# A change to a kernel

A Trainium2 kernel in raw Bass. Each change is traced through the code before it is run; then its result is given, and at the end why.

## The inputs

The reference program's inputs, by name, type and shape:

~~~text
x: float32 [32, 64, 512]
ctx_4096: float32 [32, 64, 512]
L0_xattn_Wq: float32 [64, 64]
L0_xattn_bq: float32 [64]
L0_xattn_Wk: float32 [64, 64]
L0_xattn_bk: float32 [64]
L0_xattn_Wv: float32 [64, 64]
L0_xattn_bv: float32 [64]
L0_xattn_Wo: float32 [64, 64]
L0_xattn_bo: float32 [64]
L0_ffn_W_gate: float32 [512, 8]
L0_ffn_b_gate: float32 [8]
L0_ffn_W_e: float32 [8, 512, 512]
L0_ffn_b_e: float32 [8, 512]
L1_xattn_Wq: float32 [512, 512]
L1_xattn_Wk: float32 [512, 128]
L1_xattn_Wv: float32 [512, 128]
L1_xattn_Wo: float32 [512, 512]
L1_ffn_w_gate: float32 [1376, 512]
L1_ffn_b_gate: float32 [1376]
L1_ffn_w_up: float32 [1376, 512]
L1_ffn_b_up: float32 [1376]
L1_ffn_w_down: float32 [512, 1376]
L1_ffn_b_down: float32 [512]
~~~

## The kernel

This version passes the check below. Parts that the changes do not touch are left out, as marked.

~~~python
import concourse.bass as bass
from concourse import mybir
from contextlib import ExitStack
F32 = mybir.dt.float32
F32R = mybir.dt.float32r
BF16 = mybir.dt.bfloat16
I32 = mybir.dt.int32
U32 = mybir.dt.uint32
ALU = mybir.AluOpType
ACT = mybir.ActivationFunctionType
AX = mybir.AxisListType
P = 128
BATCH, SEQ, DIM = 32, 64, 512
TILES = BATCH * SEQ // P
KD = DIM // P
# ... lines 16 to 19 left out
EXPERTS = 8
# ... lines 21 to 23 left out
KVH, GROUP, HD = 8, 4, 16
SCALE1 = HD ** -0.5
INTER = 1376
NI = -(-INTER // P)
TG = 4
def after(eng, *counts, tick):
    for n, (sem, value) in enumerate(counts):
        if not isinstance(value, int):
            eng.wait_ge(sem, value)
            if n == len(counts) - 1 or eng.engine == mybir.EngineType.SP:
                eng.sem_inc(tick, 1)
        elif value > 0:
            eng.wait_ge(sem, value)
def slot_full(t, par):
    return 16 * (t // 2 + 1) if isinstance(t, int) else t * 8 + (16 - 8 * par)
def upto(t, tiles):
    return min(t, tiles) if isinstance(t, int) else t
def pipelined(eng, tiles, stages):
    last_lag = max(lag for _, lag in stages)
    first = last_lag + 2 + last_lag % 2
    until = first + (tiles - first) // 2 * 2
    def peeled(s):
        for stage, lag in stages:
            if 0 <= s - lag < tiles:
                stage(s - lag, (s - lag) % 2)
    for s in range(first):
        peeled(s)
    with eng.Fori(first // 2, until // 2) as i:
        for odd in range(2):
            for stage, lag in stages:
                stage(2 * i + (odd - lag), (odd - lag) % 2)
    for s in range(until, tiles + last_lag):
        peeled(s)
class Ctx:
# ... lines 58 to 60 left out
    def sb(self, name, shape, dt=F32):
        return self.stack.enter_context(self.nc.sbuf_tensor(self.prefix + name, shape, dt))
    def pb(self, name):
        return self.stack.enter_context(self.nc.psum_tensor(self.prefix + name, [P, 512], F32))
# ... lines 65 to 79 left out
def layer0_phase(nc, shared, a):
    with ExitStack() as stack:
        c = Ctx(nc, stack, "a_")
        sb, pb, sem = c.sb, c.pb, c.sem
# ... lines 84 to 87 left out
        ident = sb("ident", [P, P])
        ctx_in, x_in, x_res, xn, xn2 = (sb(n, [P, 2, DIM]) for n in ("ctx_in", "x_in", "x_res", "xn", "xn2"))
        qT, kT, score, probT, attn, xT = (sb(n, [P, 2, DIM]) for n in ("qT", "kT", "score", "probT", "attn", "xT"))
# ... lines 91 to 95 left out
        smax = sb("smax", [P, 2, 8])
        rsum = sb("rsum", [P, 2, 2, 4, 1])
# ... lines 98 to 104 left out
        before, ones = sb("before", [P, P], BF16), sb("ones", [P, P], BF16)
# ... lines 106 to 115 left out
        pkq, pv, ps, pt, py, pr = (pb(n) for n in ("pkq", "pv", "ps", "pt", "py", "pr"))
        po = stack.enter_context(nc.psum_tensor("a_po", [P, 2, 512], F32))
        N_CONST = 13
        consts_loaded, zeroed, ident0, made_const = sem("consts_loaded"), sem("zeroed"), sem("ident0"), sem("made_const")
        ctx_loaded = [sem(f"ctx_loaded{i}") for i in range(2)]
# ... lines 121 to 126 left out
        k_made, k_kept, q_made, q_kept = sem("k_made"), sem("k_kept"), sem("q_made"), sem("q_kept")
        v_made, v_kept, s_made, s_shifted, exp_done = sem("v_made"), sem("v_kept"), sem("s_made"), sem("s_shifted"), sem("exp_done")
        pt_made, pt_kept, o_made, o_kept = sem("pt_made"), sem("pt_kept"), sem("o_made"), sem("o_kept")
        y_made, x1_ready, xn_ready, xn2_ready = sem("y_made"), sem("x1_ready"), sem("xn_ready"), sem("xn2_ready")
        xt_made, xt_kept, l_made, both_ready = sem("xt_made"), sem("xt_kept"), sem("l_made"), sem("both_ready")
        r_made, at_ready, count_made, pad_ready, padded = sem("r_made"), sem("at_ready"), sem("count_made"), sem("pad_ready"), sem("padded")
        norm_step, norm2_step, max_step, sum_step = sem("norm_step"), sem("norm2_step"), sem("max_step"), sem("sum_step")
        mv_ready, mv2_ready, rs_step, rs2_step, rs_ready, rs2_ready = (sem(n) for n in ("mv_ready", "mv2_ready", "rs_step", "rs2_step", "rs_ready", "rs2_ready"))
        choose_step, place_step, table_step = sem("choose_step"), sem("place_step"), sem("table_step")
        sp_tick, act_tick, pool_tick, pe_tick, dve_tick = (sem(e + "_tick") for e in ("sp", "act", "pool", "pe", "dve"))
# ... lines 137 to 143 left out
        def _(sp):
# ... lines 145 to 159 left out
            def load_ctx(t, p):
                after(sp, (v_made, t - 1), tick=sp_tick)
                sp.dma_start(ctx_in[:, p, :], c_v[t, :, :]).then_inc(ctx_loaded[p], 16)
            def load_x(t, p):
                after(sp, (xn_ready, t - 1), tick=sp_tick)
                sp.dma_start(x_in[:, p, :], x_v[t, :, :]).then_inc(x_loaded[p], 16)
            def load_weights(t, p):
                after(sp, (w_lo, t - 1), tick=sp_tick)
                sp.dma_start(wstage[:, p, :].rearrange("p (k h) -> p k h", k=2), w_v[:, bass.ds(2 * t, 2), :]).then_inc(w_loaded[p], 16)
            def load_residual(t, p):
                after(sp, (xn2_ready, t - 1), (x1_stored[p], slot_full(t, p) - 16), tick=sp_tick)
                sp.dma_start(x_res[:, p, :], x_v[t, :, :]).then_inc(res_loaded[p], 16)
# ... lines 172 to 178 stand in the diff
                sp.dma_start(shared["xs"][bass.ds(row, P), :], zero_rows[:, :]).then_inc(padded, 16)
            sp.wait_ge(padded, 16 * EXPERTS)
            for i in range(2):
                sp.wait_ge(x1_stored[i], 8 * TILES)
        @block.gpsimd
        def _(pool):
            for buf in (wk, wv, wq, wo):
                pool.memset(buf[:, :], 0.0).then_inc(zeroed, 1)
# ... lines 187 to 196 left out
            pool.memset(ident[:, :], 0.0).then_inc(ident0, 1)
# ... lines 198 to 218 left out
            def low_part(t, p):
                after(pool, (w_hi, t + 1), tick=pool_tick)
                dst = bass.ds(1024 * t, 1024)
                pool.tensor_tensor(shared["w_lo"][:, dst], wstage[:, p, :], shared["w_hi"][:, dst].bitcast(F32), ALU.subtract).then_inc(w_lo, 1)
# ... lines 223 to 228 left out
            for i in range(2):
                pool.wait_ge(scattered[i], 16 * TILES)
        @block.scalar
        def _(act):
            act.wait_ge(consts_loaded, loaded_consts[0])
            act.wait_ge(made_const, N_CONST)
            def keep_v(t, p):
                after(act, (v_made, t + 1), (o_made, t - 1), tick=act_tick)
                act.activation(v[:, p, :, 0:LH], pv[:, :].rearrange("p (h l) -> p h l", h=H0), ACT.Identity, bias=bv[:, 0:1]).then_inc(v_kept, 1)
            def norm_x(t, p):
# ... lines 239 to 243 left out
            def exponent(t, p):
                after(act, (s_shifted, t + 1), tick=act_tick)
                act.activation(score[:, p, :], score[:, p, :], ACT.Exp, scale=SCALE0).then_inc(exp_done, 1)
            def keep_probT(t, p):
                after(act, (pt_made, t + 1), (o_made, t - 1), tick=act_tick)
                act.activation(probT[:, p, :], pt[:, :], ACT.Copy).then_inc(pt_kept, 1)
            def keep_xT(t, p):
                after(act, (xt_made, t + 1), (l_made, t - 1), tick=act_tick)
                act.activation(xT[:, p, :], pt[:, :], ACT.Copy).then_inc(xt_kept, 1)
            def high_part(t, p):
                after(act, (w_loaded[p], slot_full(t, p)), tick=act_tick)
                act.activation(shared["w_hi"][:, bass.ds(1024 * t, 1024)], wstage[:, p, :], ACT.Copy).then_inc(w_hi, 1)
            pipelined(act, TILES, [(keep_xT, 4), (keep_probT, 2), (keep_v, 1), (norm_x, 0), (norm_x1, 3), (exponent, 1), (high_part, 1)])
        @block.tensor
        def _(pe):
            pe.wait_ge(consts_loaded, loaded_consts[0])
            pe.wait_ge(made_const, N_CONST)
            def make_k(t, p):
                after(pe, (ctx_loaded[p], slot_full(t, p)), (q_kept, t), tick=pe_tick)
                for j in range(4):
                    mm = pe.matmul(pkq[:, P * j:P * j + P], ctx_in[:, p, P * j:P * j + P], wk[:, :], start=True, stop=True)
                mm.then_inc(k_made, 1)
            def make_v(t, p):
                after(pe, (v_kept, t), tick=pe_tick)
                pe.matmul(pv[:, :], wv[:, :], ctx_in[:, p, :], start=True, stop=True).then_inc(v_made, 1)
            def make_q(t, p):
                after(pe, (xn_ready, t + 1), (k_kept, t + 1), tick=pe_tick)
                for j in range(4):
                    mm = pe.matmul(pkq[:, P * j:P * j + P], xn[:, p, P * j:P * j + P], wq[:, :], start=True, stop=True)
                mm.then_inc(q_made, 1)
            def make_scores(t, p):
                after(pe, (q_kept, t + 1), (s_shifted, t), tick=pe_tick)
                for j in range(4):
                    for b in range(2):
                        for r in range(2):
                            rows, cols = slice(64 * r, 64 * r + 64), slice(P * j + 64 * b, P * j + 64 * b + 64)
                            mm = pe.matmul(ps[rows, cols], qT[rows, p, cols], kT[rows, p, cols], start=True, stop=True)
                mm.then_inc(s_made, 1)
            def transpose_probs(t, p):
                after(pe, (exp_done, t + 1), (xt_kept, t - 1), tick=pe_tick)
                for j in range(4):
                    mm = pe.transpose(pt[:, P * j:P * j + P], score[:, p, P * j:P * j + P], ident[:, :])
                mm.then_inc(pt_made, 1)
            def make_attn(t, p):
                after(pe, (pt_kept, t + 1), (v_kept, t + 1), (o_kept, t), tick=pe_tick)
                for h in range(H0):
                    for b in range(2):
                        rows = slice(64 * b, 64 * b + 64)
                        mm = pe.matmul(po[rows, h // 4, 65 * (h % 4):65 * (h % 4) + 65], probT[rows, p, 64 * h:64 * h + 64],
                                       v[rows, p, h, :], start=True, stop=True)
                mm.then_inc(o_made, 1)
            def project(t, p):
                after(pe, (o_kept, t + 1), (x1_ready, t), tick=pe_tick)
                pe.matmul(py[:, :], wo[:, :], attn[:, p, :], start=True, stop=True).then_inc(y_made, 1)
            def transpose_x(t, p):
                after(pe, (xn2_ready, t + 1), (pt_kept, upto(t + 2, TILES)), tick=pe_tick)
                for j in range(4):
                    mm = pe.transpose(pt[:, P * j:P * j + P], xn2[:, p, P * j:P * j + P], ident[:, :])
                mm.then_inc(xt_made, 1)
            def make_logits(t, p):
                after(pe, (xt_kept, t + 1), (place_step, 5 * t - 4), tick=pe_tick)
                for j in range(4):
                    mm = pe.matmul(pr[:, 0:8], xT[:, p, P * j:P * j + P], wg[:, j, :], start=j == 0, stop=j == 3)
                mm.then_inc(l_made, 1)
            def make_rank(t, p):
# ... lines 309 to 315 stand in the diff
        def _(dve):
            dve.wait_ge(consts_loaded, loaded_consts[0])
            dve.wait_ge(made_const, N_CONST)
            def sum_x(t, p):
                after(dve, (x_loaded[p], slot_full(t, p)), tick=dve_tick)
                dve.bn_stats(stats[:, p, :], x_in[:, p, :]).then_inc(norm_step, 1)
            def average_x(t, p):
                after(dve, (norm_step, t + 1), (rs_ready, t - 1), tick=dve_tick)
# ... lines 324 to 326 left out
            def keep_k(t, p):
                after(dve, (k_made, t + 1), (s_made, t - 1), tick=dve_tick)
                dve.tensor_tensor(by_chunk(kT[:, p, :]), by_chunk(pkq[:, :]), bk4, ALU.add).then_inc(k_kept, 1)
            def keep_q(t, p):
                after(dve, (q_made, t + 1), (s_made, t - 1), tick=dve_tick)
                dve.tensor_tensor(by_chunk(qT[:, p, :]), by_chunk(pkq[:, :]), bq4, ALU.add).then_inc(q_kept, 1)
            bk4, bq4 = (b[:, :, :].rearrange("p (x a) o -> p x (a o)", x=1).to_broadcast([P, 4, P]) for b in (bk, bq))
            def max_scores(t, p):
                after(dve, (s_made, t + 1), tick=dve_tick)
                dve.tensor_reduce(smax[:, p, :], ps[:, :].rearrange("p (g e) -> p g e", g=8), AX.X, ALU.max).then_inc(max_step, 1)
            def shift_scores(t, p):
                after(dve, (pt_made, t - 1), (max_step, t + 1), tick=dve_tick)
                peak = smax[:, p, :].rearrange("p (g x) -> p g x", x=1).to_broadcast([P, 8, 64])
                dve.tensor_tensor(score[:, p, :].rearrange("p (g e) -> p g e", g=8), ps[:, :].rearrange("p (g e) -> p g e", g=8), peak, ALU.subtract).then_inc(s_shifted, 1)
            def heads():
                return po[:, :, 0:260].rearrange("p b (h l) -> p b h l", h=4)
            def invert_sums(t, p):
                after(dve, (o_made, t + 1), tick=dve_tick)
                dve.reciprocal(rsum[:, p, :, :], heads()[:, :, :, 64:65]).then_inc(sum_step, 1)
            def keep_attn(t, p):
                after(dve, (y_made, t - 1), (sum_step, t + 1), tick=dve_tick)
                dve.tensor_tensor(attn[:, p, :].rearrange("p (b h l) -> p b h l", b=2, h=4), heads()[:, :, :, 0:64],
                                  rsum[:, p, :, :].to_broadcast([P, 2, 4, 64]), ALU.mult).then_inc(o_kept, 1)
            def add_residual(t, p):
                after(dve, (y_made, t + 1), (res_loaded[p], slot_full(t, p)), tick=dve_tick)
                dve.scalar_tensor_tensor(x_res[:, p, :], py[:, :], bo[:, 0:1], x_res[:, p, :], ALU.add, ALU.add).then_inc(x1_ready, 1)
            def sum_x1(t, p):
                after(dve, (x1_ready, t + 1), tick=dve_tick)
                dve.bn_stats(stats2[:, p, :], x_res[:, p, :]).then_inc(norm2_step, 1)
            def average_x1(t, p):
                after(dve, (norm2_step, t + 1), (rs2_ready, t - 1), tick=dve_tick)
                dve.bn_aggr(mv2[:, p, :], stats2[:, p, :]).then_inc(mv2_ready, 1)
            def add_gate_bias(t, p):
                after(dve, (l_made, t + 1), tick=dve_tick)
                dve.tensor_tensor(logit[:, p, :], pr[:, 0:8], bg[:, :], ALU.add).then_inc(choose_step, 1)
            def sort_logits(t, p):
                after(dve, (choose_step, 4 * t + 1), tick=dve_tick)
                dve.max(top8[:, p, :], logit[:, p, :]).then_inc(choose_step, 1)
            def find_experts(t, p):
                after(dve, (choose_step, 4 * t + 2), tick=dve_tick)
                dve.max_index(chosen[:, p, :], top8[:, p, :], logit[:, p, :]).then_inc(choose_step, 1)
            def mark_experts(t, p):
# ... lines 369 to 371 left out
            def add_marks(t, p):
                after(dve, (choose_step, 4 * t + 4), (r_made, t), tick=dve_tick)
                dve.tensor_tensor(both[:, p, :], hot_kept[:, t, 0, :], hot_kept[:, t, 1, :], ALU.add).then_inc(both_ready, 1)
            def add_region(t, p):
# ... lines 376 to 378 left out
            def pick_ranks(t, p):
                after(dve, (place_step, 5 * t + 2), tick=dve_tick)
                dve.tensor_copy(seenb[:, :], seen[:, :]).then_inc(place_step, 1)
                dve.tensor_tensor(picked[:, p, :, :], hot_kept[:, t, :, :], rank[:, p, :].rearrange("p (x e) -> p x e", x=1).to_broadcast([P, 2, 8]), ALU.mult).then_inc(place_step, 1)
            def sum_ranks(t, p):
                after(dve, (place_step, 5 * t + 4), tick=dve_tick)
                dve.tensor_reduce(at_kept[:, t, :], picked[:, p, :, :], AX.X, ALU.add).then_inc(place_step, 1)
# ... lines 386 to 392 stand in the diff
                ins.then_inc(table_step, 1)
                dve.wait_ge(table_step, steps[0])
            def spread(ap, rows):
                return ap.rearrange("p (x e) -> p x e", x=1).to_broadcast([P, rows, 8])
            def each(ap, n):
                return ap.rearrange("p (e x) -> p e x", x=1).to_broadcast([P, ap.shape[1], n])
            dve.wait_ge(count_made, 1)
# ... lines 400 to 403 left out
            then(dve.tensor_reduce(nblk[:, :], over[:, :, :], AX.X, ALU.add))
            then(dve.tensor_tensor(lower[:, :, :], below[:, :, :], spread(nblk[:, :], 8), ALU.mult))
            then(dve.tensor_reduce(start[:, :], lower[:, :, :], AX.X, ALU.add))
# ... lines 407 to 428 left out
def expert_phase(nc, shared, b_e):
    with ExitStack() as stack:
        c = Ctx(nc, stack, "b_")
        sb, pb, sem = c.sb, c.pb, c.sem
        bias, ident = sb("bias", [P, EXPERTS * DIM]), sb("ident", [P, P])
        rows, biased, result = sb("rows", [P, 2, DIM]), sb("biased", [P, 2, DIM]), sb("result", [P, 2, DIM])
        rowsT_hi, rowsT_lo = sb("rowsT_hi", [P, 2, DIM], F32R), sb("rowsT_lo", [P, 2, DIM], F32R)
        pt, py = [pb(f"pt{i}") for i in range(2)], [pb(f"py{i}") for i in range(2)]
# ... lines 437 to 440 left out
        sp_tick, act_tick, pe_tick, dve_tick = (sem(e + "_tick") for e in ("sp", "act", "pe", "dve"))
# ... lines 442 to 446 left out
        def _(sp):
            def load(b, p):
                row = sp.value_load(table[0:1, 0, bass.ds(b, 1)], min_val=0, max_val=EXPERTS * REGION - P)
                after(sp, (t_made, b - 1), tick=sp_tick)
                sp.dma_start(rows[:, p, :], shared["xs"][bass.ds(row, P), :]).then_inc(rows_loaded[p], 16)
# ... lines 452 to 463 left out
        def _(pe):
            pe.wait_ge(ident_made, 1)
            def transpose_rows(b, p):
                after(pe, (rows_loaded[p], slot_full(b, p)), (lo_kept, b - 1), tick=pe_tick)
                for k in range(KD):
                    mm = pe.transpose(pt[p][:, P * k:P * k + P], rows[:, p, P * k:P * k + P], ident[:, :])
                mm.then_inc(t_made, 1)
            def multiply(b, p):
                at = pe.value_load(table[0:1, 1, bass.ds(b, 1)], min_val=0, max_val=(EXPERTS - 1) * DIM)
                after(pe, (hi_kept, b + 1), (lo_kept, b + 1), (biased_made, b - 1), tick=pe_tick)
                for k in range(KD):
                    hi, lo = rowsT_hi[:, p, P * k:P * k + P], rowsT_lo[:, p, P * k:P * k + P]
                    cols = bass.ds(at * KD + k * DIM, DIM)
                    pe.matmul(py[p][:, :], hi, w_hi[:, cols], start=k == 0, stop=False)
                    pe.matmul(py[p][:, :], hi, w_lo[:, cols], start=False, stop=False)
                    mm = pe.matmul(py[p][:, :], lo, w_hi[:, cols], start=False, stop=k == KD - 1)
                mm.then_inc(y_made, 1)
            pipelined(pe, BLOCKS, [(transpose_rows, 0), (multiply, 1)])
        @block.scalar
        def _(act):
            def keep_high(b, p):
                after(act, (t_made, b + 1), (y_made, b - 1), tick=act_tick)
                act.activation(rowsT_hi[:, p, :], pt[p][:, :], ACT.Copy).then_inc(hi_kept, 1)
# ... lines 487 to 491 left out
        def _(dve):
            dve.wait_ge(bias_loaded, 16)
            def keep_low(b, p):
                after(dve, (hi_kept, b + 1), (y_made, b - 1), tick=dve_tick)
                dve.tensor_tensor(rowsT_lo[:, p, :], pt[p][:, :], rowsT_hi[:, p, :].bitcast(F32), ALU.subtract).then_inc(lo_kept, 1)
            def add_bias(b, p):
                at = dve.value_load(table[0:1, 1, bass.ds(b, 1)], min_val=0, max_val=(EXPERTS - 1) * DIM)
                after(dve, (y_made, b + 1), (result_made, b - 1), tick=dve_tick)
                dve.tensor_tensor(biased[:, p, :], py[p][:, :], bias[:, bass.ds(at, DIM)], ALU.add).then_inc(biased_made, 1)
            pipelined(dve, BLOCKS, [(keep_low, 0), (add_bias, 1)])
GUC = 2 * KD * INTER // TILES
def layer1_phase(nc, shared, a):
    with ExitStack() as stack:
        c = Ctx(nc, stack, "c_")
        sb, pb, sem = c.sb, c.pb, c.sem
        proj_hi, proj_lo = sb("proj_hi", [P, 2, KD * DIM], F32R), sb("proj_lo", [P, 2, KD * DIM], F32R)
# ... lines 508 to 514 stand in the diff
        score, probT = sb("score", [P, 2, DIM]), sb("probT", [P, 2, DIM])
        smax, rsum = sb("smax", [P, 2, KVH]), sb("rsum", [P, 2, 2, KVH, 1])
        stats, mv, rstd = sb("stats", [P, 2, 6]), sb("mv", [P, 2, 2]), sb("rstd", [P, 2, 2])
        n_out, stats3, mv3, rstd3 = sb("n_out", [P, 2, DIM]), sb("stats3", [P, 2, 6]), sb("mv3", [P, 2, 2]), sb("rstd3", [P, 2, 2])
        ps, pt, po = ([pb(f"{n}{i}") for i in range(2)] for n in ("ps", "pt", "po"))
# ... lines 520 to 529 stand in the diff
        proj_loaded = [sem(f"proj_loaded{i}") for i in range(4)]
        x1_loaded, ctx_loaded, y_loaded, gu_loaded, x2_stored, x2_loaded, x3_stored = (
            [sem(f"{n}{i}") for i in range(2)] for n in ("x1_loaded", "ctx_loaded", "y_loaded", "gu_loaded", "x2_stored", "x2_loaded", "x3_stored"))
        sp_tick, act_tick, pool_tick, pe_tick, dve_tick = (sem(e + "_tick") for e in ("sp", "act", "pool", "pe", "dve"))
        N_CONST = 6
        stack.callback(c.clear)
        block = stack.enter_context(nc.Block())
        wq_v = a["Wq"].rearrange("(k p) n -> p k n", p=P)
        wo_v = a["Wo"].rearrange("(k p) n -> p k n", p=P)
        @block.sync
        def _(sp):
# ... lines 541 to 548 left out
            def load_x1(t, p):
                after(sp, (xn_ready, t - 1), (x2_stored[p], slot_full(t, p) - 16), tick=sp_tick)
                sp.dma_start(x_in[:, p, :], shared["x1"][t, :, :]).then_inc(x1_loaded[p], 16)
            def load_ctx(t, p):
                after(sp, (kv_made, t - 1), tick=sp_tick)
                sp.dma_start(ctxT[:, p, :], a["ctxT"][t, :, :]).then_inc(ctx_loaded[p], 16)
            def load_gate_up(t, p):
# ... lines 556 to 559 left out
            def store_x2(t, p):
                after(sp, (x2_ready, t + 1), tick=sp_tick)
                sp.dma_start(shared["x2"][t, :, :], x_in[:, p, :]).then_inc(x2_stored[p], 16)
            def load_x2(t, p):
                after(sp, (x2_stored[p], slot_full(t, p)), (x3_stored[p], slot_full(t, p) - 16), (n_ready, t - 1), tick=sp_tick)
                sp.dma_start(x_out[:, p, :], shared["x2"][t, :, :]).then_inc(x2_loaded[p], 16)
            def store_x3(t, p):
                after(sp, (x3_ready, t + 1), tick=sp_tick)
                sp.dma_start(shared["x3"][t, :, :], x_out[:, p, :]).then_inc(x3_stored[p], 16)
# ... lines 569 to 575 stand in the diff
        @block.gpsimd
        def _(pool):
            pool.memset(keys[:], 0.0).then_inc(const_made, 1)
            pool.memset(minus_half[:, :], -0.5).then_inc(const_made, 1)
            pool.memset(values[:], 0.0).then_inc(zeroed, 1)
            pool.memset(ident[:, :], 0.0).then_inc(zeroed, 1)
            pool.memset(own_head[:, :], 1.0).then_inc(zeroed, 1)
            pool.wait_ge(zeroed, 3)
            for r in range(2):
                pool.memset(values[64 * r:64 * r + 64, :, :, :, r, HD:HD + 1], 1.0).then_inc(const_made, 1)
                pool.wait_ge(const_made, 3 + r)
            pool.affine_select(out=ident[:, :], in_=ident[:, :], compare_op=ALU.not_equal, fill=1.0,
                               base=0, pattern=[[-1, P]], channel_multiplier=1).then_inc(const_made, 1)
            pool.affine_select(out=own_head[:, :], in_=own_head[:, :], compare_op=ALU.is_ge, fill=0.0,
                               base=0, pattern=[[-HD, KVH]], channel_multiplier=1).then_inc(zeroed, 1)
            pool.wait_ge(zeroed, 4)
            pool.affine_select(out=own_head[:, :], in_=own_head[:, :], compare_op=ALU.is_ge, fill=0.0,
                               base=HD - 1, pattern=[[HD, KVH]], channel_multiplier=-1).then_inc(const_made, 1)
            pool.wait_ge(const_made, N_CONST)
            def gather(t, p):
                after(pool, (x2_ready, t - 1), (y_loaded[p], 2 * slot_full(t, p) - 32), tick=pool_tick)
                pool.tensor_copy(y_at[:, p, :], shared["y_at"][:, bass.ds(2 * t, 2)]).then_inc(yat_ready, 1)
# ... lines 598 to 601 left out
            def add_first(t, p):
                after(pool, (x1_loaded[p], slot_full(t, p)), (y_loaded[p], 2 * slot_full(t, p)), tick=pool_tick)
                pool.tensor_tensor(x_in[:, p, :], x_in[:, p, :], y_in[:, p, 0, :], ALU.add).then_inc(x2_added, 1)
# ... lines 605 to 610 left out
            def scale_x2(t, p):
                after(pool, (mv_ready, t + 1), (xn_ready, t - 1), tick=pool_tick)
                inverse_deviation(t, mv[:, p, :], rstd[:, p, :], rs_step, rs_ready)
            def scale_x3(t, p):
                after(pool, (mv3_ready, t + 1), (n_ready, t - 1), tick=pool_tick)
                inverse_deviation(t, mv3[:, p, :], rstd3[:, p, :], rs3_step, rs3_ready)
            def spread_keys(t, p):
                after(pool, (kt_kept, t + 1), (s_made, 4 * t - 4), tick=pool_tick)
                for b in range(2):
                    pool.tensor_tensor(keys[:, p, b, :].rearrange("p (h e) -> p h e", h=KVH),
                                       kT[:, p, 64 * b:64 * b + 64].rearrange("p (x e) -> p x e", x=1).to_broadcast([P, KVH, 64]),
                                       own_head[:, :].rearrange("p (h x) -> p h x", x=1).to_broadcast([P, KVH, 64]), ALU.mult).then_inc(keys_ready, 1)
            def low_part(t, p):
# ... lines 624 to 630 stand in the diff
                act.wait_ge(proj_loaded[n], 16)
                act.activation(proj_hi[:, n // 2, 1024 * (n % 2):1024 * (n % 2) + 1024], stage[:, n % 2, :], ACT.Copy).then_inc(proj_hi_made, 1)
            def keep_kT(t, p):
                after(act, (kv_made, t + 1), (keys_ready, 2 * t - 2), tick=act_tick)
                act.activation(kT[:, p, :], pg[:, 0:P], ACT.Copy).then_inc(kt_kept, 1)
            def norm_x(t, p):
                after(act, (rs_ready, t + 1), (xt_made, t - 1), tick=act_tick)
                act.activation(xn[:, p, :], x_in[:, p, :], ACT.Identity, scale=rstd[:, p, 0:1], bias=rstd[:, p, 1:2]).then_inc(xn_ready, 1)
            def norm_x3(t, p):
                after(act, (rs3_ready, t + 1), (n_stored[p], slot_full(t, p) - 16), tick=act_tick)
                act.activation(n_out[:, p, :], x_out[:, p, :], ACT.Identity, scale=rstd3[:, p, 0:1], bias=rstd3[:, p, 1:2]).then_inc(n_ready, 1)
# ... lines 642 to 649 stand in the diff
                def stage_(t, p):
                    after(act, (s_shifted, 4 * t + i + 1), tick=act_tick)
                    act.activation(score[:, i % 2, :], score[:, i % 2, :], ACT.Exp, scale=SCALE1).then_inc(exp_done, 1)
                return stage_
            def keep_probT(i):
                def stage_(t, p):
                    after(act, (pt_made, 4 * t + i + 1), (o_made, 4 * t + i - 1), tick=act_tick)
                    act.activation(probT[:, i % 2, :], pt[i % 2][:, :], ACT.Copy).then_inc(pt_kept, 1)
                return stage_
            def keep_high_attn(t, p):
                after(act, (at_made, t + 1), (w_made, t - 1), tick=act_tick)
                act.activation(aT_hi[:, p, :].rearrange("p (g b q) -> p b g q", g=GROUP, b=2),
                               pg[:, :].rearrange("p (b g q) -> p b g q", b=2, g=GROUP), ACT.Copy).then_inc(ahi_kept, 1)
# ... lines 663 to 693 stand in the diff
                for k in range(KD):
                    mm = pe.matmul(pg[:, P:2 * P], rows[:, k, :], wv[:, k, :], start=k == 0, stop=k == KD - 1)
                mm.then_inc(kv_made, 1)
            def scores(i):
                def stage_(t, p):
                    after(pe, (q_kept, t + 1), (keys_ready, 2 * t + 2), (s_shifted, 4 * t + i - 1), tick=pe_tick)
                    pe.matmul(ps[i % 2][:, :], qT[:, p, P * i:P * i + P], keys[:, p, i // 2, :], start=True, stop=True).then_inc(s_made, 1)
                return stage_
            def transpose_probs(i):
                def stage_(t, p):
                    after(pe, (exp_done, 4 * t + i + 1), (pt_kept, 4 * t + i - 1), tick=pe_tick)
                    for j in range(4):
                        mm = pe.transpose(pt[i % 2][:, P * j:P * j + P], score[:, i % 2, P * j:P * j + P], ident[:, :])
                    mm.then_inc(pt_made, 1)
                return stage_
            def attend(i):
                def stage_(t, p):
                    b = i // 2
                    after(pe, (pt_kept, 4 * t + i + 1), (o_kept, 2 * t + b - 1), tick=pe_tick)
                    for j in range(4):
                        at = 136 * (i % 2) + 34 * j
                        mm = pe.matmul(po[b][:, at:at + 34], probT[:, i % 2, P * j:P * j + P],
                                       values[:, p, b, j, :, :].rearrange("p r d -> p (r d)"), start=True, stop=True)
# ... lines 717 to 723 stand in the diff
            def project(t, p):
                after(pe, (ahi_kept, t + 1), (alo_kept, t + 1), (q_kept, upto(t + 2, TILES)), tick=pe_tick)
                for g in range(GROUP):
                    hi, lo = aT_hi[:, p, P * g:P * g + P], aT_lo[:, p, P * g:P * g + P]
                    cols = slice(DIM * g, DIM * g + DIM)
                    pe.matmul(ph[:, :], hi, proj_hi[:, 1, cols], start=g == 0, stop=False)
# ... lines 730 to 738 stand in the diff
            for n in range(4):
                dve.wait_ge(proj_hi_made, n + 1)
# ... lines 741 to 751 stand in the diff
                dve.tensor_tensor(xT_lo[:, p, :], pg[:, :], xT_hi[:, p, :].bitcast(F32), ALU.subtract).then_inc(xlo_kept, 1)
            def keep_values(t, p):
                after(dve, (kt_kept, t + 1), (o_made, 4 * t - 4), tick=dve_tick)
                for r in range(2):
# ... lines 756 to 779 stand in the diff
                after(dve, (ahi_kept, t + 1), (w_made, t - 1), tick=dve_tick)
                order = "p (g b q) -> p b g q"
                dve.tensor_tensor(aT_lo[:, p, :].rearrange(order, g=GROUP, b=2), pg[:, :].rearrange("p (b g q) -> p b g q", b=2, g=GROUP),
                                  aT_hi[:, p, :].bitcast(F32).rearrange(order, g=GROUP, b=2), ALU.subtract).then_inc(alo_kept, 1)
# ... lines 784 to 795 stand in the diff
        c = Ctx(nc, stack, "d_")
        sb, pb, sem = c.sb, c.pb, c.sem
        down_hi, down_lo = sb("down_hi", [P, NI, DIM], F32R), sb("down_lo", [P, NI, DIM], F32R)
        ident = sb("ident", [P, P])
        b_gate, b_up, minus_gate, b_down = sb("b_gate", [P, NI]), sb("b_up", [P, NI]), sb("minus_gate", [P, NI]), sb("b_down", [P, DIM])
        stage, n_in, x_res = sb("stage", [P, 2, DIM]), sb("n_in", [P, TG, DIM]), sb("x_res", [P, TG, DIM])
        nT_hi, nT_lo = sb("nT_hi", [P, KD, TOK], F32R), sb("nT_lo", [P, KD, TOK], F32R)
        expo, hid = sb("expo", [P, 2, TOK]), sb("hid", [P, 2, TOK])
# ... lines 804 to 813 left out
        sp_tick, act_tick, pool_tick, pe_tick, dve_tick = (sem(e + "_tick") for e in ("sp", "act", "pool", "pe", "dve"))
# ... lines 815 to 823 left out
        def _(sp):
# ... lines 825 to 828 left out
            def load_residual(g):
# ... lines 830 to 846 left out
        def _(pool):
# ... lines 848 to 852 left out
            for i in range(NI):
                pool.wait_ge(down_hi_made, i + 1)
                w = width(i)
                pool.tensor_tensor(down_lo[0:w, i, :], stage[0:w, i % 2, :], down_hi[0:w, i, :].bitcast(F32), ALU.subtract).then_inc(down_lo_made, 1)
# ... lines 857 to 874 left out
            def exponent(g, i):
                w = width(i)
                after(act, (gate_made, NI * g + i + 1), (gated, read_before(g, i)), tick=act_tick)
                act.activation(expo[0:w, i % 2, :], pgate[i % 2][0:w, :], ACT.Exp, scale=-1.0, bias=minus_gate[0:w, i:i + 1]).then_inc(expo_made, 1)
# ... lines 879 to 993 left out
def build(nc, a, out, phases=4):
    with ExitStack() as stack:
        def sb(name, shape, dt=F32):
            return stack.enter_context(nc.sbuf_tensor(name, shape, dt))
# ... lines 998 to 1006 left out
        with ExitStack() as moe:
            shared["w_hi"] = moe.enter_context(nc.sbuf_tensor("expert_w_hi", [P, EXPERTS * EW], F32R))
# ... lines 1009 to 1052 left out
~~~

## The check

Each version is built for the chip and then run in the instruction-level simulator with its race detector on. The run must end, and the outputs must be finite and agree with the reference within bounds. A version can fail by a data race, a semaphore race, a deadlock, NaN or inf, wrong values, a read of memory that it has not written, or a refusal by the build. The simulator fills memory that was never written with NaN and refuses most reads of bytes that still belong to an earlier tile.

## Change 1, to the kernel above

~~~diff
--- before.py
+++ after.py
@@ -172,7 +172,7 @@
             def store_x1(t, p):
                 after(sp, (x1_ready, t + 1), tick=sp_tick)
                 sp.dma_start(shared["x1"][t, :, :], x_res[:, p, :]).then_inc(x1_stored[p], 16)
-            pipelined(sp, TILES, [(load_x, 0), (load_ctx, 0), (load_weights, 1), (store_x1, 5), (load_residual, 3)])
+            pipelined(sp, TILES, [(load_residual, 3), (load_x, 0), (load_ctx, 0), (load_weights, 1), (store_x1, 4)])
             sp.wait_ge(pad_ready, 1)
             for e in range(EXPERTS):
                 row = sp.value_load(padi[0:1, e:e + 1], min_val=0, max_val=EXPERTS * REGION - P)
@@ -309,7 +309,7 @@
                 after(pe, (both_ready, t + 1), (place_step, 5 * t - 2), tick=pe_tick)
                 pe.matmul(pr[:, 0:8], before[:, :], both[:, p, :], start=True, stop=False)
                 pe.matmul(pr[:, 0:8], ones[:, :], seenb[:, :], start=False, stop=True).then_inc(r_made, 1)
-            pipelined(pe, TILES, [(make_rank, 5), (make_q, 1), (transpose_x, 4), (project, 3), (transpose_probs, 2), (make_logits, 4), (make_v, 1), (make_scores, 1), (make_attn, 2), (make_k, 0)])
+            pipelined(pe, TILES, [(make_q, 1), (transpose_x, 4), (make_rank, 5), (project, 3), (transpose_probs, 2), (make_logits, 4), (make_v, 1), (make_scores, 1), (make_attn, 2), (make_k, 0)])
             pe.wait_ge(at_ready, TILES)
             pe.matmul(pr[:, 0:8], ones[:, :], seenb[:, :], start=True, stop=True).then_inc(count_made, 1)
         @block.vector
@@ -386,7 +386,7 @@
             def round_ranks(t, p):
                 after(dve, (place_step, 5 * t + 5), (scattered[p], 2 * slot_full(t, p) - 32), tick=dve_tick)
                 dve.tensor_copy(ati[:, p, :], at_kept[:, t, :]).then_inc(at_ready, 1)
-            pipelined(dve, TILES, [(add_region, 5), (keep_q, 1), (pick_ranks, 5), (add_residual, 3), (sum_ranks, 5), (sum_x, 0), (round_ranks, 5), (sum_x1, 3), (average_x, 0), (average_x1, 3), (add_gate_bias, 4), (max_scores, 1), (sort_logits, 4), (shift_scores, 1), (find_experts, 4), (invert_sums, 2), (keep_attn, 2), (mark_experts, 4), (keep_k, 0), (add_marks, 4)])
+            pipelined(dve, TILES, [(keep_q, 1), (add_region, 5), (pick_ranks, 5), (add_residual, 3), (sum_ranks, 5), (sum_x, 0), (round_ranks, 5), (sum_x1, 3), (average_x, 0), (average_x1, 3), (add_gate_bias, 4), (max_scores, 1), (sort_logits, 4), (shift_scores, 1), (find_experts, 4), (invert_sums, 2), (keep_attn, 2), (mark_experts, 4), (keep_k, 0), (add_marks, 4)])
             steps = [0]
             def then(ins):
                 steps[0] += 1
@@ -508,7 +508,7 @@
         wk, wv = sb("wk", [P, KD, P]), sb("wv", [P, KD, P])
         ident, minus_half, own_head = sb("ident", [P, P]), sb("minus_half", [P, 1]), sb("own_head", [P, KVH])
         stage = sb("stage", [P, 2, 1024])
-        x_in, x_out, xn, qT, attn, ctxT = (sb(n, [P, 2, DIM]) for n in ("x_in", "x_out", "xn", "qT", "attn", "ctxT"))
+        x_in, x_out, xn, q_rows, qT, attn, ctxT = (sb(n, [P, 2, DIM]) for n in ("x_in", "x_out", "xn", "q_rows", "qT", "attn", "ctxT"))
         y_in, y_at = sb("y_in", [P, 2, 2, DIM]), sb("y_at", [P, 2, 2], I32)
         xT_hi, xT_lo, aT_hi, aT_lo = (sb(n, [P, 2, DIM], F32R) for n in ("xT_hi", "xT_lo", "aT_hi", "aT_lo"))
         kT, keys, values = sb("kT", [P, 2, P]), sb("keys", [P, 2, 2, DIM]), sb("values", [P, 2, 2, 4, 2, HD + 1])
@@ -520,10 +520,10 @@
         pg, ph = pb("pg"), pb("ph")
         names = ("zeroed const_made weights_loaded proj_hi_made proj_lo_made gu_hi gu_lo x2_added x2_ready stat_step mv_ready rs_step "
                  "rs_ready xn_ready xt_made xhi_kept xlo_kept q_made q_kept kv_made kt_kept v_kept keys_ready s_made max_step "
-                 "s_shifted exp_done pt_made pt_kept o_made sum_step o_kept at_made ahi_kept alo_kept w_made x3_ready yat_ready")
+                 "q_rows_kept qt_made s_shifted exp_done pt_made pt_kept o_made sum_step o_kept at_made ahi_kept alo_kept w_made x3_ready yat_ready")
         (zeroed, const_made, weights_loaded, proj_hi_made, proj_lo_made, gu_hi, gu_lo, x2_added, x2_ready, stat_step, mv_ready, rs_step,
          rs_ready, xn_ready, xt_made, xhi_kept, xlo_kept, q_made, q_kept, kv_made, kt_kept, v_kept, keys_ready, s_made, max_step,
-         s_shifted, exp_done, pt_made, pt_kept, o_made, sum_step, o_kept, at_made, ahi_kept, alo_kept, w_made, x3_ready,
+         q_rows_kept, qt_made, s_shifted, exp_done, pt_made, pt_kept, o_made, sum_step, o_kept, at_made, ahi_kept, alo_kept, w_made, x3_ready,
          yat_ready) = (sem(n) for n in names.split())
         stat3_step, mv3_ready, rs3_step, rs3_ready, n_ready = (sem(n) for n in ("stat3_step", "mv3_ready", "rs3_step", "rs3_ready", "n_ready"))
         n_stored = [sem(f"n_stored{i}") for i in range(2)]
@@ -569,7 +569,7 @@
             def store_norm(t, p):
                 after(sp, (n_ready, t + 1), tick=sp_tick)
                 sp.dma_start(shared["n3"][t, :, :], n_out[:, p, :]).then_inc(n_stored[p], 16)
-            pipelined(sp, TILES, [(load_ctx, 1), (load_gate_up, 1), (store_x2, 2), (load_x1, 0), (store_x3, 5), (store_norm, 5), (load_x2, 3)])
+            pipelined(sp, TILES, [(load_ctx, 1), (load_gate_up, 1), (store_x2, 2), (store_x3, 5), (store_norm, 5), (load_x2, 3), (load_x1, 0)])
             for i in range(2):
                 sp.wait_ge(n_stored[i], 8 * TILES)
                 sp.wait_ge(x3_stored[i], 8 * TILES)
@@ -624,7 +624,7 @@
                 after(pool, (gu_hi, t + 1), tick=pool_tick)
                 dst = bass.ds(GUC * t, GUC)
                 pool.tensor_tensor(shared["gu_lo"][:, dst], stage[:, p, 0:GUC], shared["gu_hi"][:, dst].bitcast(F32), ALU.subtract).then_inc(gu_lo, 1)
-            pipelined(pool, TILES, [(gather, 0), (add_first, 1), (low_part, 2), (scale_x2, 1), (scale_x3, 4), (spread_keys, 2)])
+            pipelined(pool, TILES, [(add_first, 1), (scale_x2, 1), (scale_x3, 4), (gather, 0), (low_part, 2), (spread_keys, 2)])
         @block.scalar
         def _(act):
             for n in range(4):
@@ -642,8 +642,11 @@
             def keep_high_x(t, p):
                 after(act, (xt_made, t + 1), (q_made, t - 1), tick=act_tick)
                 act.activation(xT_hi[:, p, :], pg[:, :], ACT.Copy).then_inc(xhi_kept, 1)
+            def keep_q_rows(t, p):
+                after(act, (q_made, t + 1), (qt_made, t - 1), tick=act_tick)
+                act.activation(q_rows[:, p, :], ph[:, :], ACT.Copy).then_inc(q_rows_kept, 1)
             def keep_q(t, p):
-                after(act, (q_made, t + 1), (s_made, 4 * t - 4), tick=act_tick)
+                after(act, (qt_made, t + 1), (s_made, 4 * t - 4), tick=act_tick)
                 act.activation(qT[:, p, :].rearrange("p (b g q) -> p g b q", b=2, g=GROUP),
                                ph[:, :].rearrange("p (g b q) -> p g b q", g=GROUP, b=2), ACT.Copy).then_inc(q_kept, 1)
             def exponent(i):
@@ -663,31 +666,35 @@
             def high_part(t, p):
                 after(act, (gu_loaded[p], slot_full(t, p)), tick=act_tick)
                 act.activation(shared["gu_hi"][:, bass.ds(GUC * t, GUC)], stage[:, p, 0:GUC], ACT.Copy).then_inc(gu_hi, 1)
-            pipelined(act, TILES, [(exponent(0), 3), (exponent(1), 3), (keep_high_attn, 4), (keep_probT(0), 3), (exponent(2), 3),
-                                   (keep_probT(1), 3), (exponent(3), 3), (keep_kT, 2), (norm_x, 1), (keep_high_x, 2),
-                                   (keep_probT(2), 3), (norm_x3, 4), (keep_probT(3), 3), (keep_q, 2), (high_part, 1)])
+            pipelined(act, TILES, [(keep_high_attn, 4), (exponent(0), 3), (exponent(1), 3), (keep_probT(0), 3), (exponent(2), 3),
+                                   (keep_probT(1), 3), (keep_high_x, 2), (exponent(3), 3), (keep_probT(2), 3), (keep_kT, 2), (norm_x3, 4),
+                                   (keep_probT(3), 3), (norm_x, 1), (keep_q_rows, 2), (high_part, 1), (keep_q, 2)])
         @block.tensor
         def _(pe):
             pe.wait_ge(const_made, N_CONST)
             pe.wait_ge(weights_loaded, 32)
             pe.wait_ge(proj_lo_made, 4)
             def transpose_x(t, p):
-                after(pe, (xn_ready, t + 1), (kt_kept, t + 1), (v_kept, 4 * t + 4), tick=pe_tick)
+                after(pe, (xn_ready, t + 1), (ahi_kept, t - 1), (alo_kept, t - 1), tick=pe_tick)
                 for k in range(KD):
                     mm = pe.transpose(pg[:, P * k:P * k + P], xn[:, p, P * k:P * k + P], ident[:, :])
                 mm.then_inc(xt_made, 1)
             def make_q(t, p):
                 after(pe, (xhi_kept, t + 1), (xlo_kept, t + 1), (x3_ready, t - 1), tick=pe_tick)
+                for k in range(KD):
+                    hi, lo = xT_hi[:, p, P * k:P * k + P], xT_lo[:, p, P * k:P * k + P]
+                    cols = slice(DIM * k, DIM * k + DIM)
+                    pe.matmul(ph[:, :], hi, proj_hi[:, 0, cols], start=k == 0, stop=False)
+                    pe.matmul(ph[:, :], hi, proj_lo[:, 0, cols], start=False, stop=False)
+                    mm = pe.matmul(ph[:, :], lo, proj_hi[:, 0, cols], start=False, stop=k == KD - 1)
+                mm.then_inc(q_made, 1)
+            def transpose_q(t, p):
+                after(pe, (q_rows_kept, t + 1), tick=pe_tick)
                 for g in range(GROUP):
-                    out = ph[:, P * g:P * g + P]
-                    for k in range(KD):
-                        cols, xs = slice(DIM * k + P * g, DIM * k + P * g + P), slice(P * k, P * k + P)
-                        pe.matmul(out, proj_hi[:, 0, cols], xT_hi[:, p, xs], start=k == 0, stop=False)
-                        pe.matmul(out, proj_hi[:, 0, cols], xT_lo[:, p, xs], start=False, stop=False)
-                        mm = pe.matmul(out, proj_lo[:, 0, cols], xT_hi[:, p, xs], start=False, stop=k == KD - 1)
-                mm.then_inc(q_made, 1)
+                    mm = pe.transpose(ph[:, P * g:P * g + P], q_rows[:, p, P * g:P * g + P], ident[:, :])
+                mm.then_inc(qt_made, 1)
             def make_kv(t, p):
-                after(pe, (ctx_loaded[p], slot_full(t, p)), (alo_kept, t - 1), tick=pe_tick)
+                after(pe, (ctx_loaded[p], slot_full(t, p)), (xhi_kept, t + 1), (xlo_kept, t + 1), tick=pe_tick)
                 rows = ctxT[:, p, :].rearrange("p (k n) -> p k n", k=KD)
                 for k in range(KD):
                     pe.matmul(pg[:, 0:P], wk[:, k, :], rows[:, k, :], start=k == 0, stop=k == KD - 1)
@@ -717,7 +724,7 @@
                     mm.then_inc(o_made, 1)
                 return stage_
             def transpose_attn(t, p):
-                after(pe, (o_kept, 2 * t + 2), (xlo_kept, upto(t + 2, TILES)), tick=pe_tick)
+                after(pe, (o_kept, 2 * t + 2), (kt_kept, upto(t + 2, TILES)), (v_kept, 4 * upto(t + 2, TILES)), tick=pe_tick)
                 for i in range(4):
                     mm = pe.transpose(pg[:, P * i:P * i + P], attn[:, p, P * i:P * i + P], ident[:, :])
                 mm.then_inc(at_made, 1)
@@ -730,9 +737,10 @@
                     pe.matmul(ph[:, :], hi, proj_lo[:, 1, cols], start=False, stop=False)
                     mm = pe.matmul(ph[:, :], lo, proj_hi[:, 1, cols], start=False, stop=g == GROUP - 1)
                 mm.then_inc(w_made, 1)
-            pipelined(pe, TILES, [(scores(0), 3), (scores(1), 3), (transpose_attn, 4), (transpose_probs(0), 3), (scores(2), 3),
-                                  (transpose_probs(1), 3), (scores(3), 3), (project, 4), (make_kv, 2), (attend(0), 3), (attend(1), 3),
-                                  (transpose_x, 2), (transpose_probs(2), 3), (transpose_probs(3), 3), (make_q, 2), (attend(2), 3), (attend(3), 3)])
+            pipelined(pe, TILES, [(transpose_attn, 4), (scores(0), 3), (scores(1), 3), (project, 4), (transpose_probs(0), 3), (scores(2), 3),
+                                  (transpose_probs(1), 3), (transpose_x, 2), (scores(3), 3), (attend(0), 3), (transpose_probs(2), 3),
+                                  (make_kv, 2), (attend(1), 3), (transpose_probs(3), 3), (make_q, 2), (attend(2), 3), (attend(3), 3),
+                                  (transpose_q, 2)])
         @block.vector
         def _(dve):
             dve.wait_ge(const_made, N_CONST)
@@ -741,11 +749,13 @@
                 cols = slice(1024 * (n % 2), 1024 * (n % 2) + 1024)
                 dve.tensor_tensor(proj_lo[:, n // 2, cols], stage[:, n % 2, :], proj_hi[:, n // 2, cols].bitcast(F32), ALU.subtract).then_inc(proj_lo_made, 1)
             def add_second(t, p):
-                after(dve, (x2_added, t + 1), (rs_ready, t - 1), tick=dve_tick)
+                after(dve, (x2_added, t + 1), tick=dve_tick)
                 dve.tensor_tensor(x_in[:, p, :], x_in[:, p, :], y_in[:, p, 1, :], ALU.add).then_inc(x2_ready, 1)
+            def sum_x2(t, p):
                 after(dve, (x2_ready, t + 1), tick=dve_tick)
                 dve.bn_stats(stats[:, p, :], x_in[:, p, :]).then_inc(stat_step, 1)
-                after(dve, (stat_step, t + 1), tick=dve_tick)
+            def average_x2(t, p):
+                after(dve, (stat_step, t + 1), (rs_ready, t - 1), tick=dve_tick)
                 dve.bn_aggr(mv[:, p, :], stats[:, p, :]).then_inc(mv_ready, 1)
             def keep_low_x(t, p):
                 after(dve, (xhi_kept, t + 1), (q_made, t - 1), tick=dve_tick)
@@ -756,24 +766,30 @@
                     for b in range(2):
                         made = pg[64 * b:64 * b + 64, P:2 * P].rearrange("p (j r d) -> p j r d", j=4, r=2)
                         dve.tensor_copy(values[64 * r:64 * r + 64, p, b, :, r, 0:HD], made[:, :, r, :]).then_inc(v_kept, 1)
+            def score_rows(i):
+                return ps[i % 2][:, :].rearrange("p (h e) -> p h e", h=KVH)
+            def max_scores(i):
+                def stage_(t, p):
+                    after(dve, (s_made, 4 * t + i + 1), tick=dve_tick)
+                    dve.tensor_reduce(smax[:, i % 2, :], score_rows(i), AX.X, ALU.max).then_inc(max_step, 1)
+                return stage_
             def shift_scores(i):
                 def stage_(t, p):
-                    n = 4 * t + i
-                    after(dve, (s_made, n + 1), tick=dve_tick)
-                    rows = ps[i % 2][:, :].rearrange("p (h e) -> p h e", h=KVH)
-                    dve.tensor_reduce(smax[:, i % 2, :], rows, AX.X, ALU.max).then_inc(max_step, 1)
-                    after(dve, (max_step, n + 1), (pt_made, n - 1), tick=dve_tick)
+                    after(dve, (max_step, 4 * t + i + 1), (pt_made, 4 * t + i - 1), tick=dve_tick)
                     peak = smax[:, i % 2, :].rearrange("p (h x) -> p h x", x=1).to_broadcast([P, KVH, 64])
-                    dve.tensor_tensor(score[:, i % 2, :].rearrange("p (h e) -> p h e", h=KVH), rows, peak, ALU.subtract).then_inc(s_shifted, 1)
+                    dve.tensor_tensor(score[:, i % 2, :].rearrange("p (h e) -> p h e", h=KVH), score_rows(i), peak, ALU.subtract).then_inc(s_shifted, 1)
+                return stage_
+            def heads(b):
+                return po[b][:, 0:272].rearrange("p (c h d) -> p c h d", c=2, h=KVH)
+            def invert_sums(b):
+                def stage_(t, p):
+                    after(dve, (o_made, 4 * t + 2 * b + 2), tick=dve_tick)
+                    dve.reciprocal(rsum[:, b, :, :, :], heads(b)[:, :, :, HD:HD + 1]).then_inc(sum_step, 1)
                 return stage_
             def keep_attn(b):
                 def stage_(t, p):
-                    n = 2 * t + b
-                    after(dve, (o_made, 4 * t + 2 * b + 2), tick=dve_tick)
-                    heads = po[b][:, 0:272].rearrange("p (c h d) -> p c h d", c=2, h=KVH)
-                    dve.reciprocal(rsum[:, b, :, :, :], heads[:, :, :, HD:HD + 1]).then_inc(sum_step, 1)
-                    after(dve, (sum_step, n + 1), (at_made, t - 1), tick=dve_tick)
-                    dve.tensor_tensor(attn[:, p, 256 * b:256 * b + 256].rearrange("p (c h d) -> p c h d", c=2, h=KVH), heads[:, :, :, 0:HD],
+                    after(dve, (sum_step, 2 * t + b + 1), (at_made, t - 1), tick=dve_tick)
+                    dve.tensor_tensor(attn[:, p, 256 * b:256 * b + 256].rearrange("p (c h d) -> p c h d", c=2, h=KVH), heads(b)[:, :, :, 0:HD],
                                       rsum[:, b, :, :, :].to_broadcast([P, 2, KVH, HD]), ALU.mult).then_inc(o_kept, 1)
                 return stage_
             def keep_low_attn(t, p):
@@ -784,12 +800,16 @@
             def add_attn(t, p):
                 after(dve, (w_made, t + 1), (x2_loaded[p], slot_full(t, p)), tick=dve_tick)
                 dve.tensor_tensor(x_out[:, p, :], ph[:, :], x_out[:, p, :], ALU.add).then_inc(x3_ready, 1)
-                after(dve, (x3_ready, t + 1), (rs3_ready, t - 1), tick=dve_tick)
+            def sum_x3(t, p):
+                after(dve, (x3_ready, t + 1), tick=dve_tick)
                 dve.bn_stats(stats3[:, p, :], x_out[:, p, :]).then_inc(stat3_step, 1)
-                after(dve, (stat3_step, t + 1), tick=dve_tick)
+            def average_x3(t, p):
+                after(dve, (stat3_step, t + 1), (rs3_ready, t - 1), tick=dve_tick)
                 dve.bn_aggr(mv3[:, p, :], stats3[:, p, :]).then_inc(mv3_ready, 1)
-            pipelined(dve, TILES, [(shift_scores(0), 3), (shift_scores(1), 3), (keep_low_attn, 4), (shift_scores(2), 3), (add_second, 1),
-                                   (shift_scores(3), 3), (add_attn, 4), (keep_values, 2), (keep_attn(0), 3), (keep_low_x, 2), (keep_attn(1), 3)])
+            pipelined(dve, TILES, [(max_scores(0), 3), (keep_low_attn, 4), (shift_scores(0), 3), (max_scores(1), 3), (add_second, 1),
+                                   (shift_scores(1), 3), (sum_x2, 1), (add_attn, 4), (average_x2, 1), (max_scores(2), 3), (sum_x3, 4),
+                                   (shift_scores(2), 3), (average_x3, 4), (keep_low_x, 2), (max_scores(3), 3), (keep_values, 2),
+                                   (shift_scores(3), 3), (invert_sums(0), 3), (keep_attn(0), 3), (invert_sums(1), 3), (keep_attn(1), 3)])
 def ffn_phase(nc, shared, a, out):
     TOK, GROUPS, LAST = TG * P, TILES // TG, NI - 1
     with ExitStack() as stack:
~~~

### Trace

**Step 1. Inventory.**
- Layer 0 SP: `load_residual` moves first in the list; `store_x1` goes from lag 5 to lag 4 (x_res, x1_stored).
- Layer 0 PE: `make_rank` moves behind `make_q` and `transpose_x` (bank pr).
- Layer 0 DVE: `keep_q` and `add_region` swap.
- Layer 1 buffers: new `q_rows` [P, 2, 512] F32; new semaphores q_rows_kept and qt_made.
- Layer 1 SP and Pool: stage lists are reordered.
- Layer 1 ACT: new `keep_q_rows`; `keep_q` waits on qt_made; new order.
- Layer 1 PE: `transpose_x`, `make_kv` and `transpose_attn` get new waits (bank pg); `make_q` swaps operands; new `transpose_q` (bank ph); new order.
- Layer 1 DVE: fused stages are split into `sum_x2`, `average_x2`, `max_scores`, `shift_scores`, `invert_sums`, `keep_attn`, `sum_x3` and `average_x3`; new order.

**Step 2. Layer 0 SP.** Can `load_residual(t)` overwrite x_res before the store of t-2? It runs at step t+3 and waits for x1_stored[p] at slot_full-16. `store_x1(t-2)` is issued at step t+2, one step earlier. For t=2 the value is 16, met by the store of tile 0. Does `store_x1(s-4)` block the queue? It needs `add_residual(s-4)` of DVE step s-1, whose load was issued at SP step s-1. The new maximum lag is 4, so `first` is 6, still even, and the final count is 8*16=128 per parity. No cycle appears here.

**Step 3. Layer 0 PE and DVE.** Do pr and pt stay ordered? `make_logits(s-4)` waits for place_step 5t-4, which is `add_region(s-5)` of the same DVE step. That needs r_made from `make_rank(s-5)`, still ahead of `make_logits` on PE. `keep_q(s-1)` needs `make_q(s-1)`, now first on PE. `transpose_x(s-4)` waits for pt_kept of s-3, made one step earlier. These close on those waits.

**Step 4. Space.** The printed layer 1 tensors, in bytes per partition:
- projections 32768, wk/wv 4096, ident/minus_half/own_head 548, stage 8192;
- seven DIM pairs 28672, y_in/y_at 8208, xT/aT 16384;
- kT/keys/values 1024+8192+1088, score/probT 8192;
- smax, rsum, stats, mv and rstd 272, n_out and its small tensors 4176.

The sum is 121812. If gu_hi and gu_lo hold 16*GUC = 11008 words each, they add 88064, giving 209876. The Trainium skill's SBUF page puts usable space at about 208 KiB, leaving about 3116 bytes. The outer allocations are left out, so this is probably enough but not provable.

**Step 5. Query path.** Is the new product the same? The stationary `hi` is [dim chunk, token] and the moving operand is [dim chunk, 512 features], so ph holds [token, feature]. `transpose_q` turns each 128-column chunk into [feature, token], which the old code made directly. The three hi/lo terms survive. q_rows is written by `keep_q_rows` before `transpose_q` reads it, by q_rows_kept t+1. Its slot is reused only after qt_made t-1. Bank ph goes to `project(t)` after q_kept t+2, and back to `make_q(t)` after x3_ready t-1. Both ends hold. F32 transposes against the F32 ident are legal, and ACT may read PSUM.

**Step 6. Bank pg.** In a middle step, `transpose_attn(s-4)` waits for kt_kept s-2 and v_kept 4(s-2). `transpose_x(s-2)` waits for ahi/alo_kept s-3, and `make_kv(s-2)` for xhi/xlo_kept s-1. Each overwrite is covered. At step 3 no `transpose_attn` exists, so what protects values of tile 0 in pg from `transpose_x(1)`? `scores(0)` needs keys_ready 2, hence kt_kept 1. `transpose_probs(0)` needs exp_done 1, hence s_shifted 1. That increment follows `keep_values(0)` on the DVE queue, which the skill's PSUM page calls strict FIFO. `attend` of tile 0 leans on the same chain. It is thinner than an explicit wait, but DVE runs those copies first.

**Step 7. Cross-engine order at layer 1 step 3.** Lag 3 means tile 0 and lag 2 means tile 1. The early part runs: PE gives scores(0) and scores(1); DVE gives s_shifted 1 and, after `add_second(2)`, 2. `add_second(2)` needs `add_first(2)`, first on Pool at step 3, with x_in loaded at SP step 2. ACT does exponent(0), exponent(1) and keep_probT(0). DVE `shift_scores(2)` needs max_step 3 and pt_made 1 and gives s_shifted 3. ACT does exponent(2), keep_probT(1) and keep_high_x(1); DVE does keep_low_x(1) and max_scores(3).

**Step 8. The next stages.** The ACT list continues `(keep_high_x, 2), (exponent(3), 3), (keep_probT(2), 3), (keep_kT, 2)`. The DVE list continues `(max_scores(3), 3), (keep_values, 2), (shift_scores(3), 3)`. Can both advance?
- DVE is at `keep_values(1)`: `after(dve, (kt_kept, t + 1), ...)` wants kt_kept 2. So far `keep_kT(0)` of step 2 has given 1.
- The second increment comes from `keep_kT(1)`, behind `exponent(3)` on ACT.
- ACT is at `exponent(3)` for tile 0: `(s_shifted, 4 * t + i + 1)` wants 4. Only 3 have been given.
- The fourth comes from `shift_scores(3)`, behind `keep_values(1)` on DVE.

**Step 9. Could another increment break this?** In the printed code kt_kept is incremented only in `keep_kT` and s_shifted in layer 1 only in `shift_scores`. `pipelined` emits the stages in list order, and the waits sit in each engine's own stream. In the old lists `shift_scores(3)` stood before `keep_values`, so ACT was released. The new lists close the loop: ACT exponent(3), DVE shift_scores(3), DVE keep_values(1), ACT keep_kT(1), ACT exponent(3).

**Step 10. Remaining places.** `invert_sums` to `keep_attn` is joined by sum_step, and stats to mv by stat_step. PE could still issue `make_kv(1)`, since xhi_kept and xlo_kept reach 2; this releases neither waiter, because `keep_kT` is not reached.

**Step 11. Weighing.** The space margin and the tile 0 ordering are possible concerns only. The ACT/DVE cycle occurs on every schedule at layer 1 step 3, in the peeled prologue. The forecast is a deadlock there.

Verdict before the run: it deadlocks (chance of passing: 3 in 100).

### Result

The version deadlocked.

~~~text
DeadlockException: Deadlock detected!
simulate(): machine quiescent with 12 timeline(s) still parked — deadlock:
  Core 0: DVE waits for ACT, ACT waits for DVE.
  The program has branches, so an instruction said to be still to come may never run.
  Core 0: DVE is stuck at I-5658 (TensorCopy, kernel.py:768): c_kt_kept (Sem199) is 1 and must be >= 2. ACT I-4106 (Activation, kernel.py:635) would add 1, but comes 3 instructions after I-4101, where ACT is stuck; 6 more instructions would add to it.
  Core 0: ACT is stuck at I-4101 (Activation, kernel.py:655): c_s_shifted (Sem206) is 3 and must be >= 4. DVE I-5664 (TensorTensor, kernel.py:780) would add 1, but comes 5 instructions after I-5658, where DVE is stuck; 28 more instructions would add to it.
  Core 0: SP is stuck at I-3440 (EventSemaphore, just before kernel.py:551): c_xn_ready (Sem192) is 2 and must be >= 3. ACT I
~~~

## Trying a fix

Step 8 found this loop: DVE waits in `keep_values(1)` with `c_kt_kept` 1 of 2, ACT in `exponent(3)` with `c_s_shifted` 3 of 4. The new DVE list set it off; putting `shift_scores(3)` back before `keep_values` breaks it and leaves ACT's new order alone.

~~~diff
--- before.py
+++ after.py
@@ -809,6 +809,6 @@
             pipelined(dve, TILES, [(max_scores(0), 3), (keep_low_attn, 4), (shift_scores(0), 3), (max_scores(1), 3), (add_second, 1),
                                    (shift_scores(1), 3), (sum_x2, 1), (add_attn, 4), (average_x2, 1), (max_scores(2), 3), (sum_x3, 4),
-                                   (shift_scores(2), 3), (average_x3, 4), (keep_low_x, 2), (max_scores(3), 3), (keep_values, 2),
-                                   (shift_scores(3), 3), (invert_sums(0), 3), (keep_attn(0), 3), (invert_sums(1), 3), (keep_attn(1), 3)])
+                                   (shift_scores(2), 3), (average_x3, 4), (keep_low_x, 2), (max_scores(3), 3), (shift_scores(3), 3),
+                                   (keep_values, 2), (invert_sums(0), 3), (keep_attn(0), 3), (invert_sums(1), 3), (keep_attn(1), 3)])
 def ffn_phase(nc, shared, a, out):
     TOK, GROUPS, LAST = TG * P, TILES // TG, NI - 1
~~~

`shift_scores(3)` needs only `max_step` and `pt_made`, both supplied earlier in the step, so `exponent(3)` and then `keep_kT` can run. PE reaches `make_kv` without waiting for either of them. No count or space total changes. What remains is a fault that the deadlock hid: at step 3 the reads of tile 0 in `pg` are ordered only through DVE's own order. A pass is likely. Chance of passing: 84 in 100.

The patched version passed the check.

The run confirms that the moved stage breaks the cycle; the patched version was not run on a chip. The patch cures the fault and gives up one piece of the new DVE order. Putting `(keep_kT, 2)` before `(exponent(3), 3)` on ACT looks possible too, untested. The forecast's "ordered only through DVE's own order" is too wide: `keep_kT`'s read of tile 0 is ordered through `keys_ready`. Nor is what remains "a fault that the deadlock hid": `transpose_probs(0)` waits for `exp_done`, which follows `s_shifted` and so `keep_values(0)`, and the run found no race there.

## Why change 1 failed

The rule comes from the code and the message: a wait must not depend on an increment that is queued, directly or through another engine, behind that wait. Before the change `shift_scores(3)` stood ahead of `keep_values` on DVE, so ACT was released and could go on to `keep_kT`. The engines' separate instruction streams and semaphore waits make a chip hang too (not run).

The trace in hindsight. The forecast of the trace was right. Steps 8 and 9 decided it: they named both waits, their values and the loop of four stages.

Step 4 is false in "kT/keys/values 1024+8192+1088". `values` is [P, 2, 2, 4, 2, 17], or 544 words, which is 2176 bytes. The printed sum is therefore 122900, not 121812; with the assumed `gu_hi` and `gu_lo` it is 210964, not 209876, and the margin is about 2,000, not 3116. That step also rested on left-out allocations.

The builds of the failing and the patched version settle the space doubt. The patched version's pass settles, for the simulator, the tile 0 ordering doubt of step 6: the patch moves `keep_values` only within a step, so `keep_values(0)` of step 2 still stands before `shift_scores(0)` of step 3.

To carry over. When the stage lists of several engines are reordered, follow each wait, in every peeled step and in the loop, to its increment and on through the waits that the increment is queued behind. The chain must not lead back to work queued behind the first wait. Here it did so at step 3, where stages of lag 2 and lag 3 first run together.
